# A change to a kernel

A Trainium2 kernel in raw Bass. Each change is traced through the code before it is run; then its result is given, and at the end why.

## The inputs

From the reference program:

~~~python
kernel_name = 'mk_hybrid_d2_jaxref_r8_5c1448'
~~~

The reference program's inputs, by name, type and shape:

~~~text
L0_attn_a_hidden_states: float32 [8, 256, 256]
L0_attn_a_q_a_w: float32 [192, 256]
L0_attn_a_q_a_ln_w: float32 [192]
L0_attn_a_q_b_w: float32 [3072, 192]
L0_attn_a_kv_a_w: float32 [128, 256]
L0_attn_a_kv_a_ln_w: float32 [64]
L0_attn_a_kv_b_w: float32 [4096, 64]
L0_attn_a_o_w: float32 [256, 2048]
L0_attn_b_Wq: float32 [256, 2048]
L0_attn_b_Wk: float32 [256, 2048]
L0_attn_b_Wv: float32 [256, 2048]
L0_attn_b_Wa: float32 [256, 16]
L0_attn_b_ba: float32 [16]
L0_attn_b_Wb: float32 [256, 16]
L0_attn_b_bb: float32 [16]
L0_attn_b_Wg: float32 [256, 2048]
L0_attn_b_Wo: float32 [2048, 256]
L0_attn_b_conv_q_w: float32 [2048, 1, 4]
L0_attn_b_conv_q_b: float32 [2048]
L0_attn_b_conv_k_w: float32 [2048, 1, 4]
L0_attn_b_conv_k_b: float32 [2048]
L0_attn_b_conv_v_w: float32 [2048, 1, 4]
L0_attn_b_conv_v_b: float32 [2048]
L0_attn_b_ln_w: float32 [128]
L0_attn_b_ln_b: float32 [128]
L0_ffn_weight: float32 [256, 256]
L0_ffn_bias: float32 [256]
L1_attn_a_Wq_a: float32 [256, 192]
L1_attn_a_q_norm_w: float32 [192]
L1_attn_a_Wq_b: float32 [192, 3072]
L1_attn_a_Wk_rope: float32 [256, 64]
L1_attn_a_Wkv_a: float32 [256, 64]
L1_attn_a_kv_norm_w: float32 [64]
L1_attn_a_Wkv_b: float32 [64, 4096]
L1_attn_a_Wo: float32 [2048, 256]
L1_attn_b_Wq: float32 [256, 256]
L1_attn_b_bq: float32 [256]
L1_attn_b_Wk: float32 [256, 256]
L1_attn_b_bk: float32 [256]
L1_attn_b_Wv: float32 [256, 256]
L1_attn_b_bv: float32 [256]
L1_attn_b_Wo: float32 [256, 256]
L1_attn_b_bo: float32 [256]
L1_ffn_ln1_w: float32 [256]
L1_ffn_ln2_w: float32 [256]
L1_ffn_Wq: float32 [256, 256]
L1_ffn_Wk: float32 [256, 256]
L1_ffn_Wv: float32 [256, 256]
L1_ffn_Wo: float32 [256, 256]
L1_ffn_A: float32 [256, 16]
L1_ffn_B: float32 [16, 1024]
L1_ffn_W_in_base: float32 [1024, 256]
L1_ffn_W_up_base: float32 [1024, 256]
L1_ffn_W_down: float32 [256, 1024]
~~~

## The kernel

This version passes the check below. Parts that the changes do not touch are left out, as marked.

~~~python
import concourse.bass as bass
from concourse import mybir
from collections import namedtuple
from contextlib import ExitStack
F32 = mybir.dt.float32
BF16 = mybir.dt.bfloat16
ALU = mybir.AluOpType
ACT = mybir.ActivationFunctionType
AX = mybir.AxisListType
P = 128
NB = 8
T = 256
# ... lines 13 to 21 left out
        self.per, self.base = per, 0
# ... lines 23 to 28 left out
class Core:
    def __init__(self, ctx, nc, ins):
        def sb(name, shape, dt=F32):
            return ctx.enter_context(nc.sbuf_tensor(name, shape, dt))
# ... lines 33 to 46 left out
        self.banks = ctx.enter_context(nc.psum_tensor("bank", [P, 8, 512], F32))
        self.bank = [self.banks[:, i] for i in range(8)]
# ... lines 49 to 73 left out
        columns = 1
# ... lines 75 to 81 left out
        self.core, self.ctx, self.name, self.prefix = core, ctx, name, prefix
# ... lines 83 to 230 left out
Opening = namedtuple("Opening", [
    "overlay_end", "set_up_pool", "set_up_dve", "xnT_pe", "xnT_act", "ab_pe", "ab_raw_act",
    "ab_act", "ab_dve", "gates_sp", "alpha_sp", "project_pe", "evacuate_act", "taps_dve",
    "sigmoid_act", "silu", "decay_dve", "last_dve", "kk_pe", "nT_dve", "n_pe", "n_act"])
def mla_sublayer(core, g, tern, call, following, opening):
# ... lines 236 to 248 left out
    with ExitStack() as ctx:
        def sb(name, shape, dt=F32):
            return ctx.enter_context(nc.sbuf_tensor(f"{tag}{name}", shape, dt))
# ... lines 252 to 301 left out
        sums = sb("sums", [P, 2, 2, NT])
# ... lines 303 to 312 left out
        b_prep, b_q, b_s, b_pT, b_o, b_y = (core.bank[0], core.bank[1], core.bank[3:5],
# ... lines 314 to 360 left out
        def ternary_copy_act(act, b):
# ... lines 362 to 366 left out
            nc.scalar.copy(ternary_xnT(b)[:].rearrange("p c t -> p (c t)"), ternary_bank(b)[:, :])\
# ... lines 368 to 417 left out
        def query_weights_pe(pe, half):
            pe.wait_ge(g.queries_in, queries_in)
            for c in range(2):
                rows = (P, QL1)[c]
                for j in range(8):
                    h = half * 8 + j
                    last = nc.tensor.matmul(core.bank[1 + 2 * half + c][0:rows, j * CL:(j + 1) * CL],
# ... lines 425 to 427 left out
        def query_weights_dve(dve):
            for half in range(2):
                for c, dst in ((0, wq0), (1, wq1)):
                    rows = (P, QL1)[c]
                    dve.wait_ge(g.wq_in_psum, 4 * call + 2 * half + c + 1)
                    nc.vector.tensor_copy(
                        dst[0:rows, half * 8:half * 8 + 8, 0:CL],
                        core.bank[1 + 2 * half + c][0:rows].rearrange("p (h c) -> p h c", h=8))\
# ... lines 436 to 455 left out
        def output_weights_act(act):
            if after_attention:
                act.wait_ge(tern.weight_step, WEIGHT_STEPS)
            for n, bank in enumerate(OUT_BANKS):
                act.wait_ge(g.w_out_in_psum, 4 * call + n + 1)
                nc.scalar.copy(w_out[:, 2 * n:2 * n + 2].rearrange("p a b -> p (a b)"),
# ... lines 462 to 525 left out
        def prep_early_act(act, it):
# ... lines 527 to 529 left out
            nc.scalar.copy(core.xnT[:].rearrange("p c t -> p (c t)"), b_prep[:, :])\
                .then_inc(core.xnT_ready.sem, 1)
        def prep_lat_act(act, it, tiles):
            for t in tiles:
# ... lines 534 to 537 left out
                nc.scalar.copy(lat[:, t], b_prep[:, 0:LAT]).then_inc(g.lat_ready.sem, 1)
# ... lines 539 to 558 left out
        def prep_late_act(act, it):
            half = (it + 1) % 2
            act.wait_ge(*g.latT_in_psum(it, 1))
            act.wait_ge(*g.scores_in_psum(it, 0))
            nc.scalar.copy(latT[:, half].rearrange("p a t -> p (a t)"), b_prep[:, :])\
                .then_inc(g.latT_ready.sem, 1)
            act.wait_ge(*g.latT_in_psum(it, 2))
            nc.scalar.copy(qT1[0:QL1, half], b_qT1).then_inc(g.latT_ready.sem, 1)
# ... lines 567 to 604 left out
        def abs_act(act, n):
            act.wait_ge(*g.q_in_psum(0, n + 1))
            act.wait_ge(*g.scores_in_psum(0, 2 * n - 2))
            nc.scalar.copy(q[0:CL, n % 2].rearrange("p j t -> p (j t)"), b_q[0:CL, :])\
# ... lines 609 to 620 left out
        def max_dve(dve, n, j):
# ... lines 622 to 624 left out
            for t, cols in enumerate((slice(0, P), slice(P, 3 * P))):
                last = masked_max_dve(core, probs[:, h % AHEAD, cols], b_s[j][:, cols], cols,
                                      nmax[:, h % AHEAD, t:t + 1])
            last.then_inc(g.max_ready.sem, 1)
        def exp_act(act, n, j):
# ... lines 630 to 633 left out
            for t, cols in enumerate((slice(0, P), slice(P, 3 * P))):
                own = probs[:, h % AHEAD, cols]
# ... lines 636 to 653 left out
        def transposed_act(act, n, j):
# ... lines 655 to 658 left out
            nc.scalar.copy(probsT[:, j, lo:hi], b_pT[j][:, lo:hi]).then_inc(g.probsT_ready.sem, 1)
# ... lines 660 to 693 left out
        def project_out_pe(pe, n):
# ... lines 695 to 698 left out
            for t in range(NT):
                last = nc.tensor.matmul(b_y[:, t * D:(t + 1) * D], oT[:, n % 2, t * P:(t + 1) * P],
# ... lines 701 to 703 left out
        def residual_dve(dve, it):
            dve.wait_ge(*g.y_done(it, PAIRS))
            xb = core.x[:, it].rearrange("p t d -> p (t d)")
            nc.vector.tensor_tensor(xb, xb, b_y[:, :], ALU.add).then_inc(core.x_updated.sem, 1)
# ... lines 708 to 710 left out
        with nc.Block() as block:
# ... lines 712 to 876 left out
            def _(act):
# ... lines 878 to 887 left out
                for n in range(PAIRS_ALL + 1):
# ... lines 889 to 904 left out
                    if last_slot == 1:
                        act.wait_ge(*g.lat_in_psum(NB - 2, NT))
                        act.wait_ge(tern.y_in_psum, NB - 2)
                        opening.xnT_act(act, 0, 0)
# ... lines 909 to 979 left out
GROUPS = H // GH
CHUNKS = GROUPS * NT
UNITS = NB * CHUNKS
ALL_GROUPS = NB * GROUPS
LEVELS = 6
STEPS = LEVELS + 2
HALF = P // 2
# ... lines 987 to 990 left out
MINUS_PLUS, PLUS_PLUS, TWICE = 0, HALF, 3 * HALF
class Delta:
    def __init__(self, ctx, core):
# ... lines 994 to 996 left out
        self.ab_raw = sem("ab_raw")
        self.beta_ready = sem("d_beta_ready")
        self.running_ready = sem("d_running_ready")
        self.gates_stored = sem("d_gates_stored")
        self.alpha_in = [sem("d_alpha0_in"), sem("d_alpha1_in")]
        self.running_in = sem("d_running_in")
        self.proj_in_psum, self.proj_out = sem("proj_in_psum"), sem("proj_out")
        self.tap_done, self.sigmoid_ready = sem("tap_done"), sem("sigmoid_ready")
        self.qkv_ready = sem("qkv_ready")
        self.decay_ready, self.last_ready = sem("decay_ready"), sem("d_last_ready")
        self.kk_in_psum, self.nT_ready = sem("kk_in_psum"), sem("nT_ready")
        self.qk_in_psum, self.pT_ready = sem("d_qk_in_psum"), sem("pT_ready")
        self.n_in_psum, self.n_ready = sem("n_in_psum"), sem("n_ready")
        self.v_in_psum, self.v_ready = sem("d_v_in_psum"), sem("d_v_ready")
        self.k_in_psum, self.k_ready = sem("d_k_in_psum"), sem("d_k_ready")
        self.kq_decayed = sem("kq_decayed")
        self.step_in_psum, self.step_out = sem("d_step_in_psum"), sem("d_step_out")
        self.y_in_psum, self.y_ready = sem("dy_in_psum"), sem("dy_ready")
        self.yw_ready = sem("yw_ready")
        self.state_in_psum, self.state_ready = sem("state_in_psum"), sem("state_ready")
        self.ks_in_psum, self.rhs_ready = sem("ks_in_psum"), sem("rhs_ready")
        self.o_in_psum, self.o_stats, self.o_mv = sem("do_in_psum"), sem("o_stats"), sem("o_mv")
        self.o_var, self.o_rstd, self.o_normal = sem("o_var"), sem("o_rstd"), sem("o_normal")
        self.oT_in_psum, self.oT_affine = sem("doT_in_psum"), sem("oT_affine")
        self.og_ready, self.out_done = sem("og_ready"), sem("out_done")
def delta_weights(core, ctx):
    w = Weights(core, ctx, "d", "d_")
    HW = H * P
    w.k, w.q, w.v, w.g = (w.load(n, [P, KC, HW]) for n in ("wk", "wq", "wv", "wg"))
    w.o = w.load("wo", [P, H, D])
    w.a, w.b = w.load("wa", [P, KC, H]), w.load("wb", [P, KC, H])
    w.bias_a, w.bias_b = w.load("ba", [H, 1]), w.load("bb", [1, H])
    w.taps = w.load("taps", [P, 3, H, TAPS])
    w.tap_bias = w.load("tap_bias", [P, 3, H])
    w.ln_w, w.ln_b = w.load("o_w", [P, 1]), w.load("o_b", [P, 1])
    return w
def need(eng, sem, count):
    if count > 0:
        eng.wait_ge(sem, count)
def delta_sublayer(core, mla, tern, w):
    nc, ins = core.nc, core.ins
    with ExitStack() as ctx:
        g = Delta(ctx, core)
        w_k, w_q, w_v, w_g, w_o, w_a, w_b = w.k, w.q, w.v, w.g, w.o, w.a, w.b
        b_a, b_b, taps, tap_bias, o_w, o_b = (w.bias_a, w.bias_b, w.taps, w.tap_bias, w.ln_w,
                                              w.ln_b)
        alpha_d = nc.dram_tensor("d_alpha_rows", (NB, H, T), F32).ap()
        running_d = nc.dram_tensor("d_running_rows", (NB, H, P + 1), F32).ap()
        lay = Overlay(nc)
        alphaT = lay("d_alphaT", [H, T])
        running = lay("d_running", [H, P + 1])
        zeros = lay("d_zeros", [H, P])
        beta = lay("d_beta", [P, 2, NT, H])
        nbeta = lay("d_nbeta", [P, 2, NT, H])
        g_decay = lay("d_g_decay", [P, GH, P + 1])
        raw, sigm = lay("d_raw", [P, 2, 2, T]), lay("d_sigm", [P, 2, 2, T])
        last_w = lay("d_last_w", [P, 2, GH])
        signs = lay("d_signs", [P, 5 * HALF], BF16)
        alpha = [lay("d_alpha0", [P, GH, P])]
        decay = [lay("d_decay0", [P, GH, P + 1])]
        nT0, n0 = [lay("d_nT0", [P, GH, P])], [lay("d_n0", [P, GH, P])]
# ... lines 1058 to 1064 stand in the diff
        def convolved(G, r):
            if G == 0:
                return (kT, qT, vT)[r // 2][0][:, 2 * (r % 2):2 * (r % 2) + 2]
            return acc[:, r % 3]
        def set_up_pool(pool):
            pool.wait_ge(*mla.v_ready(NB - 2, 1))
            nc.gpsimd.memset(zeros[:], 0.0)
            nc.gpsimd.memset(decay[0][:, :, 0:1], 0.0).then_inc(g.set_up, 1)
        def set_up_dve(dve):
            nc.vector.memset(running[:, 0:1], 1.0)
            for r in range(2):
                rows = slice(r * HALF, (r + 1) * HALF)
                for n, factor in enumerate((-1.0, 1.0, 1.0, 2.0, 2.0)):
                    nc.vector.tensor_scalar(signs[rows, n * HALF:(n + 1) * HALF],
                                            core.ident[rows, rows], factor, None, ALU.mult)
        def xnT_pe(pe, b, rounds):
            pe.wait_ge(*core.ln_out(ln_at(b), NT))
            need(pe, g.proj_out, rounds)
            transpose_tokens_pe(core, b_proj, core.xn, core.ln_out, ln_at(b))\
                .then_inc(core.xnT_in_psum.sem, 1)
        def xnT_act(act, b, rounds):
            act.wait_ge(*core.xnT_in_psum(ln_at(b), 1))
            need(act, g.proj_in_psum, rounds)
            need(act, g.ab_in_psum, b)
            nc.scalar.copy(core.xnT[:].rearrange("p c t -> p (c t)"), b_proj[:, :])\
                .then_inc(core.xnT_ready.sem, 1)
        def ab_pe(pe, b):
            bank = b_qk if b > 0 else b_proj
            if b == 0:
                w.wait(pe)
            pe.wait_ge(*core.xnT_ready(ln_at(b), 1))
            need(pe, g.v_ready, b * CHUNKS - 2)
            need(pe, g.pT_ready, b * CHUNKS - 2)
            for c in range(KC):
                nc.tensor.matmul(bank[0:H, 0:T], w_a[:, c], core.xnT[:, c], start=(c == 0),
                                 stop=(c == KC - 1))
            for t in range(NT):
                out = bank[:, T + t * H:T + (t + 1) * H]
                for c in range(KC):
                    nc.tensor.matmul(out, core.xnT[:, c, t * P:(t + 1) * P], w_b[:, c],
                                     start=(c == 0), stop=False)
                last = nc.tensor.matmul(out, core.ones_row[:, 0:P], b_b[:], start=False, stop=True)
            last.then_inc(g.ab_in_psum, 1)
        def ab_raw_act(act):
            act.wait_ge(g.ab_in_psum, 1)
            nc.scalar.copy(alphaT[:], b_proj[0:H, 0:T])
            nc.scalar.copy(beta[:, 0].rearrange("p t h -> p (t h)"), b_proj[:, T:T + NT * H])\
                .then_inc(g.ab_raw, 1)
        def ab_act(act, b):
            if b == 0:
                w.wait(act)
                act.wait_ge(g.ab_raw, 1)
            else:
                act.wait_ge(g.ab_in_psum, b + 1)
            need(act, g.gates_stored, 32 * b)
            need(act, g.running_ready, b)
            need(act, g.pT_ready, (b - 1) * CHUNKS)
            need(act, g.last_ready, (b - 1) * GROUPS)
            own = beta[:, b % 2].rearrange("p t h -> p (t h)")
            nc.scalar.activation(alphaT[:], b_qk[0:H, 0:T] if b > 0 else alphaT[:], ACT.Sigmoid,
                                 bias=b_a[:])
# ... lines 1126 to 1141 left out
        def alpha_sp(sp, u):
            b, grp, c = u // CHUNKS, (u // 2) % GROUPS, u % 2
# ... lines 1144 to 1168 left out
        def evacuate_act(act, q):
# ... lines 1170 to 1186 left out
            nc.scalar.copy(wide(raw[:, r % 2]), b_proj[:, :]).then_inc(g.proj_out, 1)
# ... lines 1188 to 1237 left out
        def last_dve(dve, u):
            G, h0, c, buf, tok = where(u)
            dve.wait_ge(g.decay_ready, u + 1)
            dve.wait_ge(g.ab_ready, u // CHUNKS + 1)
            need(dve, g.yw_ready, G - 1)
            nc.vector.tensor_tensor(last_w[:, buf], decay[u % 2][:, :, P],
                                    beta[:, (u // CHUNKS) % 2, 0, h0:h0 + GH], ALU.mult)\
# ... lines 1245 to 1254 left out
        def nT_dve(dve, u):
# ... lines 1256 to 1258 left out
            dve.wait_ge(g.beta_ready, u // CHUNKS + 1)
            if u == 1:
                dve.wait_ge(g.set_up, 2)
            need(dve, g.step_in_psum, STEPS * (u - 2) + 1)
            for j in range(GH):
                last = nc.vector.scalar_tensor_tensor(
                    out=nT0[u % 2][:, j], in0=b_kk[:, j * P:(j + 1) * P],
                    scalar=nbeta[:, (u // CHUNKS) % 2, c, h0 + j:h0 + j + 1],
# ... lines 1267 to 1274 left out
        def n_act(act, u):
            act.wait_ge(g.n_in_psum, u + 1)
            need(act, g.step_in_psum, STEPS * (u - 2) + LEVELS + 1)
            nc.scalar.copy(wide(n0[u % 2][:]), b_kk[:, :]).then_inc(g.n_ready, 1)
        def k_pe(pe, u):
            G, h0, c, buf, tok = where(u)
            need(pe, g.n_ready, min(u + 2, UNITS))
# ... lines 1282 to 1285 left out
        def k_act(act, u):
            G = u // 2
            act.wait_ge(g.k_in_psum, G + 1)
            need(act, g.state_in_psum, G)
            nc.scalar.copy(wide(k_tok[:]), b_kk[:, :]).then_inc(g.k_ready, 1)
        opening = Opening(
            lay.next, set_up_pool, set_up_dve, xnT_pe, xnT_act, ab_pe, ab_raw_act, ab_act, ab_dve,
# ... lines 1293 to 1295 left out
        def sb(name, shape, dt=F32):
            return ctx.enter_context(nc.sbuf_tensor(f"d_{name}", shape, dt))
# ... lines 1298 to 1301 left out
        nT0.append(sb("nT1", [P, GH, P]))
        n0.append(sb("n1", [P, GH, P]))
        for halves, name in ((kT, "kT1"), (qT, "qT1"), (vT, "vT1"), (gT, "gT1")):
            halves.append(sb(name, [P, GH, T]))
        pT, v_tok = (sb(n, [P, 2, GH, P]) for n in ("pT", "v_tok"))
        k_tok, kg, qg = (sb(n, [P, GH, P]) for n in ("k_tok", "kg", "qg"))
        power = sb("power", [P, 2, 3 * P])
        corner = sb("corner", [P, 2, P])
        tT = sb("tT", [P, 2, GH, P])
        y, state = sb("y", [P, GH, P]), sb("state", [P, GH, P])
        yw = rhs = sb("yw", [P, GH, P])
        o_st, o_mv = sb("o_st", [P, GH, 6]), sb("o_mv", [P, GH, 2])
        o_var, o_rs = sb("o_var", [P, GH]), sb("o_rs", [P, GH])
        o_n, oT, og = (sb(n, [P, GH, P]) for n in ("o_n", "oT", "og"))
        def v_pe(pe, u):
            G, h0, c, buf, tok = where(u)
            pe.wait_ge(g.qkv_ready, G * CONV + 6)
            need(pe, g.pT_ready, u)
            if u % CHUNKS == CHUNKS - 2 and u + 2 < UNITS:
                pe.wait_ge(g.ab_ready, u // CHUNKS + 2)
            elif u == 0:
                pe.wait_ge(g.ab_ready, 1)
            for j in range(GH):
                last = nc.tensor.transpose(b_qk[:, j * P:(j + 1) * P], vT[buf][:, j, tok],
                                           core.ident[:])
            last.then_inc(g.v_in_psum, 1)
        def v_act(act, u):
            act.wait_ge(g.v_in_psum, u + 1)
            need(act, g.y_in_psum, u - 1)
            need(act, g.rhs_ready, u // 2)
            nc.scalar.copy(wide(v_tok[:, u % 2]), b_qk[:, :]).then_inc(g.v_ready, 1)
        def qk_pe(pe, u):
            G, h0, c, buf, tok = where(u)
            pe.wait_ge(g.qkv_ready, G * CONV + 4)
            pe.wait_ge(g.v_ready, u + 1)
            for j in range(GH):
                last = nc.tensor.matmul(b_qk[:, j * P:(j + 1) * P], kT[buf][:, j, tok],
                                        qT[buf][:, j, tok], start=True, stop=True)
            last.then_inc(g.qk_in_psum, 1)
        def pT_dve(dve, u):
            G, h0, c, buf, tok = where(u)
            dve.wait_ge(g.qk_in_psum, u + 1)
            need(dve, g.o_in_psum, u - 1)
            for j in range(GH):
                last = nc.vector.scalar_tensor_tensor(
                    out=pT[:, u % 2, j], in0=b_qk[:, j * P:(j + 1) * P],
                    scalar=beta[:, (u // CHUNKS) % 2, c, h0 + j:h0 + j + 1],
                    in1=decay[u % 2][:, j, 1:P + 1], op0=ALU.mult, op1=ALU.mult)
            last.then_inc(g.pT_ready, 1)
        def kq_pool(pool, G):
            buf, tok = G % 2, slice(P, T)
            pool.wait_ge(g.running_in, 16 * (G + 1))
            pool.wait_ge(g.qkv_ready, G * CONV + 4)
            need(pool, g.ks_in_psum, G)
            need(pool, g.o_in_psum, 2 * G)
            nc.gpsimd.tensor_tensor(kg[:], kT[buf][:, :, tok], g_decay[:, :, 0:P], ALU.mult)\
                .then_inc(g.kq_decayed, 1)
            nc.gpsimd.tensor_tensor(qg[:], qT[buf][:, :, tok], g_decay[:, :, 1:P + 1], ALU.mult)\
                .then_inc(g.kq_decayed, 1)
        TILES = [(s, r) for r in range(2) for s in range(2)]
        half = lambda i: slice(i * HALF, (i + 1) * HALF)
# ... lines 1363 to 1369 stand in the diff
                            tile_position=(r * HALF, s * HALF), skip_group_check=True)
            def constant(lo, source, start):
                for s, r in TILES:
                    nc.tensor.matmul(lhsT=core.ident_bf[half(r), half(r)],
                                     rhs=signs[half(r), source:source + P], start=start, stop=False,
                                     **tile(s, r, lo, P))
            if l == 0:
                for pair in range(2):
                    constant(pair * P, MINUS_PLUS, pair == 0)
                constant(lo_a, PLUS_PLUS, False)
            elif l < LEVELS - 1:
                constant(lo_a, TWICE, True)
            for pair in range(2):
                lo_v, lo_t, lo_u = pair * P, pair * P + HALF, lo_a + pair * HALF
                def operands(s, r):
                    if l == 0:
                        j = 2 * pair + s
                        return (n0[u % 2][half(r), j, half(r)], nT0[u % 2][half(r), j, half(r)],
                                core.ident[half(r), half(r)])
                    return (power[half(r), s, lo_u:lo_u + HALF], power[half(r), s, lo_v:lo_t],
                            power[half(r), s, lo_t:lo_t + HALF])
                for s, r in TILES:
                    uT, v, t = operands(s, r)
                    if 0 < l < LEVELS - 2:
                        nc.tensor.matmul(lhsT=uT, rhs=power[half(r), s, lo_v:lo_v + P], start=False,
                                         stop=True, **tile(s, r, lo_v, P))
                    elif l == 0:
                        nc.tensor.matmul(lhsT=uT, rhs=v, start=False, stop=True,
                                         **tile(s, r, lo_v, HALF))
                    elif l == LEVELS - 2:
                        nc.tensor.matmul(lhsT=uT, rhs=t, start=False, stop=True,
                                         **tile(s, r, lo_t, HALF))
                    else:
                        last = nc.tensor.matmul(lhsT=uT, rhs=t, start=(pair == 0), stop=True,
                                                **tile(s, r, pair * P + s * HALF, HALF))
                if l == 0:
                    for s, r in TILES:
                        uT, v, t = operands(s, r)
                        nc.tensor.matmul(lhsT=uT, rhs=t, start=False, stop=True,
                                         **tile(s, r, lo_t, HALF))
                if l < LEVELS - 1:
                    for s, r in TILES:
                        uT, v, t = operands(s, r)
                        last = nc.tensor.matmul(lhsT=v, rhs=uT, start=False, stop=True,
                                                **tile(s, r, lo_u, HALF))
            last.then_inc(g.step_in_psum, 1)
        def step_act(act, u, l):
            act.wait_ge(g.step_in_psum, STEPS * u + l + 1)
            if l < LEVELS - 1:
                nc.scalar.copy(power[:], b_step[:, :, 0:3 * P]).then_inc(g.step_out, 1)
                return
            need(act, g.y_in_psum, u - 1)
            for i in range(2):
                heads = tT[half(i), u % 2, :, half(i)].rearrange("p (q s) t -> p s q t", s=2)
                last = nc.scalar.copy(
                    heads, b_step[half(i), :, 0:2 * P].rearrange("p s (q t) -> p s q t", q=2)
                    [:, :, :, half(i)])
            last.then_inc(g.step_out, 1)
        def corner_pe(pe, u):
            pe.wait_ge(g.step_out, STEPS * u + LEVELS)
            for j in range(GH):
                pair, c = j // 2, j % 2
                cols = slice(3 * P + pair * HALF, 3 * P + (pair + 1) * HALF)
                nc.tensor.matmul(b_step[half(c), 0, cols], tT[half(0), u % 2, j, half(0)],
                                 core.ident[half(0), half(0)], start=True, stop=True,
                                 tile_position=(0, c * HALF), skip_group_check=True)
                last = nc.tensor.matmul(b_step[half(c), 1, cols], n0[u % 2][half(1), j, half(0)],
                                        tT[half(1), u % 2, j, half(1)], start=True, stop=True,
                                        tile_position=(HALF, c * HALF), skip_group_check=True)
            last.then_inc(g.step_in_psum, 1)
        def corner_act(act, u):
            act.wait_ge(g.step_in_psum, STEPS * u + LEVELS + 1)
# ... lines 1442 to 1458 stand in the diff
            pe.wait_ge(g.step_out, STEPS * (e + 1))
            if c == 0:
                pe.wait_ge(g.v_ready, e + 1)
            else:
                pe.wait_ge(g.rhs_ready, e // 2 + 1)
            need(pe, g.y_ready, e)
            if e == 0:
                pe.wait_ge(g.set_up, 3)
            for j in range(GH):
                last = nc.tensor.matmul(b_y[:, j * P:(j + 1) * P], tT[:, e % 2, j],
                                        v_tok[:, 0, j] if c == 0 else rhs[:, j],
                                        start=True, stop=True)
            last.then_inc(g.y_in_psum, 1)
        def y_act(act, e):
            act.wait_ge(g.y_in_psum, e + 1)
            need(act, g.o_in_psum, e)
            need(act, g.yw_ready, (e + 1) // 2)
            nc.scalar.copy(wide(y[:]), b_y[:, :]).then_inc(g.y_ready, 1)
        def yw_dve(dve, e):
            G = e // 2
            dve.wait_ge(g.y_ready, e + 1)
            dve.wait_ge(g.last_ready, G + 1)
            need(dve, g.state_in_psum, G)
            for j in range(GH):
                last = nc.vector.tensor_scalar(yw[:, j], y[:, j], last_w[:, G % 2, j:j + 1], None,
                                               ALU.mult)
            last.then_inc(g.yw_ready, 1)
        def state_pe(pe, e):
            G = e // 2
            pe.wait_ge(g.yw_ready, G + 1)
            pe.wait_ge(g.k_ready, G + 1)
            for j in range(GH):
                last = nc.tensor.matmul(b_y[:, j * P:(j + 1) * P], k_tok[:, j], yw[:, j],
                                        start=True, stop=True)
            last.then_inc(g.state_in_psum, 1)
        def state_act(act, e):
            G = e // 2
            act.wait_ge(g.state_in_psum, G + 1)
            need(act, g.ks_in_psum, G)
            need(act, g.o_in_psum, 2 * G)
            nc.scalar.copy(wide(state[:]), b_y[:, :]).then_inc(g.state_ready, 1)
        def ks_pe(pe, e):
            G = e // 2
            pe.wait_ge(g.state_ready, G + 1)
            pe.wait_ge(g.kq_decayed, 2 * G + 2)
            for j in range(GH):
                last = nc.tensor.matmul(b_y[:, j * P:(j + 1) * P], kg[:, j], state[:, j],
                                        start=True, stop=True)
            last.then_inc(g.ks_in_psum, 1)
        def rhs_dve(dve, e):
            G = e // 2
            dve.wait_ge(g.ks_in_psum, G + 1)
            dve.wait_ge(g.v_ready, e + 2)
            need(dve, g.y_in_psum, e)
            nc.vector.tensor_tensor(wide(rhs[:]), wide(v_tok[:, 1]), b_y[:, :], ALU.subtract)\
                .then_inc(g.rhs_ready, 1)
        def o_pe(pe, e):
            G, c = e // 2, e % 2
            pe.wait_ge(g.y_ready, e + 1)
            pe.wait_ge(g.pT_ready, e + 1)
            need(pe, g.oT_affine, e)
# ... lines 1520 to 1559 left out
        def oT_act(act, e):
            act.wait_ge(g.oT_in_psum, e + 1)
            need(act, g.og_ready, e)
            nc.scalar.activation(wide(oT[:]), b_o[:, :], ACT.Identity, scale=o_w[:], bias=o_b[:])\
                .then_inc(g.oT_affine, 1)
        def og_pool(pool, e):
            G, h0, c, buf, tok = where(e)
            pool.wait_ge(g.oT_affine, e + 1)
# ... lines 1568 to 1571 left out
        def out_pe(pe, e):
            G, h0, c, buf, tok = where(e)
            first, final = e % CHUNKS < 2, e % CHUNKS >= CHUNKS - 2
            pe.wait_ge(g.og_ready, e + 1)
            if e % CHUNKS == 0:
                pe.wait_ge(*core.x_updated(e // CHUNKS, 0))
            for j in range(GH):
                last = nc.tensor.matmul(b_out[:, c * D:(c + 1) * D], og[:, j], w_o[:, h0 + j],
                                        start=(e % CHUNKS == 0 and j == 0),
                                        stop=(final and j == GH - 1), skip_group_check=True)
            last.then_inc(g.out_done, 1)
        def residual_dve(dve, b):
            dve.wait_ge(g.out_done, CHUNKS * (b + 1))
            xb = core.x[:, b].rearrange("p t d -> p (t d)")
            nc.vector.tensor_tensor(xb, xb, b_out[:, :], ALU.add).then_inc(core.x_updated.sem, 1)
        def rounds_of(u):
            q = (u // 2 + 1) * RPG + (u % 2) * 4
            return q if q < ALL_GROUPS * RPG else None
        with nc.Block() as block:
            @block.sync
            def _(sp):
                for u in range(UNITS - 1):
                    alpha_sp(sp, u + 1)
                    if u % CHUNKS == CHUNKS - 2 and u + 2 < UNITS:
                        gates_sp(sp, u // CHUNKS + 1)
            @block.tensor
            def _(pe):
                for u in range(UNITS + 1):
                    e, n, q = u - 1, u % CHUNKS, rounds_of(u)
                    live = u < UNITS
                    if live:
                        step_pe(pe, u, 0)
                    if e >= 0:
                        y_pe(pe, e)
                    if u + 1 < UNITS:
                        kk_pe(pe, u + 1)
                    if n == CHUNKS - 2 and u + 2 < UNITS:
                        ab_pe(pe, u // CHUNKS + 1)
                    if live:
                        step_pe(pe, u, 1)
                    if q is not None:
                        project_pe(pe, q)
                    if live:
                        step_pe(pe, u, 2)
                    if e >= 0:
                        o_pe(pe, e)
                        if e % 2 == 0:
                            state_pe(pe, e)
                    if live:
                        step_pe(pe, u, 3)
                    if q is not None:
                        project_pe(pe, q + 1)
                    if u + 1 < UNITS:
                        n_pe(pe, u + 1)
                    if live:
                        v_pe(pe, u)
                        step_pe(pe, u, 4)
                    if q is not None:
                        project_pe(pe, q + 2)
                    if live and u % 2 == 0:
                        k_pe(pe, u)
                    if e >= 0 and e % 2 == 0:
                        ks_pe(pe, e)
                    if live:
                        step_pe(pe, u, 5)
                    if e >= 0:
                        oT_pe(pe, e)
                    if live:
                        qk_pe(pe, u)
# ... lines 1641 to 1652 stand in the diff
                for u in range(UNITS + 1):
                    e, n, G = u - 1, u % CHUNKS, u // 2
                    ahead = G + 1 if G + 1 < ALL_GROUPS and u < UNITS else None
                    if u + 1 < UNITS:
                        decay_dve(dve, u + 1)
                        if u % 2 == 1:
                            last_dve(dve, u + 1)
                    if u % 2 == 1 and ahead is not None:
                        taps_dve(dve, ahead, 3)
                    if e >= 0 and e % 2 == 0:
                        yw_dve(dve, e)
                    if n == 1 and u > 1:
                        residual_dve(dve, u // CHUNKS - 1)
                    if u + 1 < UNITS:
                        nT_dve(dve, u + 1)
                    if u % 2 == 0 and ahead is not None:
                        taps_dve(dve, ahead, 0)
                    if n == CHUNKS - 2 and u + 2 < UNITS:
                        ab_dve(dve, u // CHUNKS + 1)
                    if e >= 0:
                        o_stats_dve(dve, e)
                    if e >= 0 and u % 2 == 0:
                        o_normal_dve(dve, e)
                    if ahead is not None:
                        taps_dve(dve, ahead, 1 if u % 2 == 0 else 4)
                    if e >= 0 and u % 2 == 1:
                        o_normal_dve(dve, e)
                    if u % 2 == 0 and ahead is not None:
                        silu(dve, ahead, 0)
                    if e >= 0 and e % 2 == 0:
                        rhs_dve(dve, e)
                    if ahead is not None:
                        taps_dve(dve, ahead, 2 if u % 2 == 0 else 5)
                    if u < UNITS:
                        pT_dve(dve, u)
                    if u % 2 == 0 and ahead is not None:
                        silu(dve, ahead, 1)
                    if n == 3 and u + 5 < UNITS:
                        ln_stats_dve(core, dve, ln_at(u // CHUNKS + 1), u // CHUNKS + 1)
                    if n == 4 and u + 4 < UNITS:
                        ln_normalize_dve(core, dve, ln_at(u // CHUNKS + 1), u // CHUNKS + 1)
                residual_dve(dve, NB - 1)
            @block.scalar
            def _(act):
                for u in range(UNITS + 1):
                    e, n, G, q = u - 1, u % CHUNKS, u // 2, rounds_of(u)
                    live, odd = u < UNITS, u % 2
                    ahead = G + 1 if G + 1 < ALL_GROUPS and live else None
                    if live:
                        step_act(act, u, 0)
                    if e >= 0:
                        y_act(act, e)
                    if odd and ahead is not None:
                        sigmoid_act(act, ahead, 2)
                    if not odd and u < UNITS:
                        sigmoid_act(act, G, 5)
                    if n == CHUNKS - 2 and u + 2 < UNITS:
                        ab_act(act, u // CHUNKS + 1)
                    if live:
                        step_act(act, u, 1)
                    if q is not None:
                        evacuate_act(act, q)
                    if live:
                        step_act(act, u, 2)
                    if e >= 0 and e % 2 == 0:
                        state_act(act, e)
                    if live:
                        step_act(act, u, 3)
                    if q is not None:
                        evacuate_act(act, q + 1)
                    if u + 1 < UNITS:
                        n_act(act, u + 1)
                    if live:
                        v_act(act, u)
                        step_act(act, u, 4)
                    if ahead is not None:
                        sigmoid_act(act, ahead, 3 if odd else 0)
# ... lines 1730 to 1737 stand in the diff
                    if ahead is not None:
# ... lines 1739 to 1750 stand in the diff
                pool.wait_ge(g.set_up, 2)
                nc.gpsimd.memset(tT[half(1), :, :, half(0)], 0.0).then_inc(g.set_up, 1)
                pool.wait_ge(g.set_up, 3)
                for u in range(UNITS + 1):
                    e, n, G = u - 1, u % CHUNKS, u // 2
                    ahead = G + 1 if G + 1 < ALL_GROUPS and u < UNITS else None
                    if u % 2 == 0 and u < UNITS:
                        silu(pool, G, 5)
                    if u % 2 == 1 and ahead is not None:
                        silu(pool, ahead, 2)
                    if e >= 0:
                        o_rstd_pool(pool, e)
                    if u % 2 == 0 and u < UNITS:
                        kq_pool(pool, G)
                    if u % 2 == 1 and ahead is not None:
                        silu(pool, ahead, 3)
                    if e >= 0:
                        og_pool(pool, e)
                    if u % 2 == 1 and ahead is not None:
                        silu(pool, ahead, 4)
                    if n == 3 and u + 5 < UNITS:
                        ln_rstd_pool(core, pool, ln_at(u // CHUNKS + 1))
        core.ln_ran(NB - 1)
HD = D // H
GS = 4
SETS = H // GS
ROUNDS = 2
FF = 1024
FC = FF // P
HIDDEN_STEPS = FC
VW = 32
FFN, ROTARY = "F", "R"
ORDER = ([(FFN, b) for b in range(5)] +
         [item for b in range(3) for item in ((ROTARY, b), (FFN, 5 + b))] +
         [item for b in range(4) for item in ((ROTARY, 3 + b), (FFN, b))] +
         [(ROTARY, 7)] + [(FFN, b) for b in range(4, NB)])
ITEMS = len(ORDER)
SLOTS = ITEMS * SETS
RANK = [sum(kind == ORDER[j][0] for kind, _ in ORDER[:j]) for j in range(ITEMS)]
F_ITEMS = [j for j in range(ITEMS) if ORDER[j][0] == FFN]
LATE = SLOTS - 12
RATE = 1.3
STEPS_DEEP = 4
TOKENS_DEEP = 8
MOD_DEEP = 6
OT_DEEP = 4
def closing_jobs():
    jobs, waiting, credit, s = {}, [], 0.0, 0
    while s <= SLOTS or waiting:
        if s % SETS == 0 and 0 < s <= SLOTS:
            j = s // SETS - 1
            kind = ORDER[j][0]
            waiting += [(kind, j, n) for n in range(HIDDEN_STEPS if kind == FFN else 1)]
        credit = min(credit + (RATE if s < LATE else 2.0), 2.99) if waiting else 1.0
        here = []
        while waiting and credit >= 1.0 and len(here) < 2 and (not here or waiting[0][1] == here[0][1]):
            here.append(waiting.pop(0))
            credit -= 1.0
        if here:
            jobs[s] = here
# ... lines 1811 to 1858 left out
def small_stream(core, wf, wr, out):
    nc = core.nc
    with ExitStack() as ctx:
        def sb(name, shape, dt=F32):
            return ctx.enter_context(nc.sbuf_tensor(f"s_{name}", shape, dt))
# ... lines 1864 to 1881 left out
        heads, b_side, b_step, b_y = (core.banks[:, 0:GS], core.bank[7],
# ... lines 1883 to 1978 left out
        def xnT_act(act, j):
            act.wait_ge(*core.xnT_in_psum(j - 1, 1))
            old = j - TOKENS_DEEP
            if is_ffn(old):
                need(act, g.gate_up_in_psum, HIDDEN_STEPS * (RANK[old] + 1))
            need(act, g.qk_in_psum, ROUNDS * (old + 1))
            nc.scalar.copy(xT[:, j % TOKENS_DEEP].rearrange("p c t -> p (c t)"), b_side[:, :])\
                .then_inc(core.xnT_ready.sem, 1)
# ... lines 1987 to 1995 left out
        def v_evacuate(eng, j):
# ... lines 1997 to 1999 left out
            if is_ffn(j):
                last = nc.scalar.copy(v[:, j % 2, :, :, 0:HD], values)
# ... lines 2002 to 2021 left out
        def qk_act(act, j, r_):
            need(act, g.qk_in_psum, ROUNDS * j + r_ + 1)
            own_rows_act(act, j, r_, b_side[:, 0:T])
            nc.scalar.copy(qk[:, j % 2, r_, 1], b_side[:, T:2 * T]).then_inc(g.qk_ready, 1)
# ... lines 2026 to 2095 left out
        def side_act(act, j, k):
# ... lines 2097 to 2100 left out
            elif -1 <= j < ITEMS - 1:
                if k == 1:
                    xnT_act(act, j + 1)
# ... lines 2104 to 2116 left out
        def scores_pe(pe, s):
# ... lines 2118 to 2121 left out
            for cols, tok, keys in ((slice(0, P), slice(0, P), P),
                                    (slice(P, 3 * P), slice(P, T), T)):
                for i in range(GS):
                    rows = slice(32 * i, 32 * (i + 1))
                    last = nc.tensor.matmul(heads[:, i, cols], qm[rows, j % 2, k // 2, k % 2, tok],
                                            qk[rows, j % 2, k // 2, 1, 0:keys],
                                            start=(cols.start == 0), stop=True, tile_position=(32 * i, 0),
                                            skip_group_check=True)
            last.then_inc(g.scores_in_psum, 1)
        def max_dve(dve, s, members_):
            need(dve, g.scores_in_psum, s + 1)
            need(dve, g.probsT_in_psum, GS * (s - 1))
            for i in members_:
                for t, cols in ((0, slice(0, P)), (1, slice(P, 3 * P))):
                    masked_max_dve(core, probs[:, s % 2, i, cols], heads[:, i, cols], cols,
                                   nmax[:, s % 2, t, i:i + 1]).then_inc(g.max_ready, 1)
        def exp_act(act, s):
            for i in range(GS):
                for t, cols in ((0, slice(0, P)), (1, slice(P, 3 * P))):
                    need(act, g.max_ready, 2 * (GS * s + i) + t + 1)
                    own = probs[:, s % 2, i, cols]
# ... lines 2143 to 2145 left out
        def transposes_pe(pe, s):
            for i in range(GS):
                need(pe, g.probs_ready, GS * s + i + 1)
                for n in range(3):
                    last = nc.tensor.transpose(heads[:, i, n * P:(n + 1) * P],
                                               probs[:, s % 2, i, n * P:(n + 1) * P], core.ident[:])
                last.then_inc(g.probsT_in_psum, 1)
        def copy_act(act, s):
            need(act, g.pv_in_psum, s)
            for i in (0, 2):
                need(act, g.probsT_in_psum, GS * s + i + 1)
                nc.scalar.copy(probsT[:, i], heads[:, i, 0:SCORE_COLS]).then_inc(g.copied_act, 1)
        def copy_dve(dve, s):
            need(dve, g.pv_in_psum, s)
            for i in (1, 3):
                need(dve, g.probsT_in_psum, GS * s + i + 1)
                nc.vector.tensor_copy(probsT[:, i], heads[:, i, 0:SCORE_COLS])\
# ... lines 2163 to 2183 left out
        def oT_dve(dve, s):
            j, k = s // SETS, s % SETS
            cols = slice(HD * (k % 2), HD * (k % 2 + 1))
# ... lines 2187 to 2191 left out
            nc.vector.tensor_tensor(blocks(scaled[:])[:, :, cols], blocks(turned[:])[:, :, 0:HD],
# ... lines 2193 to 2201 left out
        def out_pe(pe, j):
            need(pe, g.oT_ready, 2 * (j + 1))
            need(pe, g.residual_done, j)
            for c in range(KC):
                for t in range(NT):
                    last = nc.tensor.matmul(b_y[:, t * D:(t + 1) * D],
# ... lines 2208 to 2230 left out
        def gate_up_pe(pe, j, step):
            f = HIDDEN_STEPS * RANK[j] + step
            need(pe, g.act_ready, f - 1)
            for n, w in enumerate((wf.w_up, wf.w_in)):
                for c in range(KC):
                    nc.tensor.matmul(b_step[f % 2][:, n * T:(n + 1) * T],
# ... lines 2237 to 2239 left out
        def modulate_pe(pe, j, step):
            f = HIDDEN_STEPS * RANK[j] + step
            need(pe, g.modh_ready, RANK[j] + 1)
            nc.tensor.matmul(b_step[f % 2][:, T:2 * T], wf.b[:, step * P:(step + 1) * P],
                             modh[:, RANK[j] % MOD_DEEP], start=False, stop=True,
                             skip_group_check=True).then_inc(g.gate_up_in_psum, 1)
        def gate_act(act, j, step):
# ... lines 2247 to 2249 left out
            nc.scalar.activation(gate_t[:, f % 2], b_step[f % 2][:, T:2 * T], ACT.Tanh, scale=0.5)\
                .then_inc(g.gate_tanh, 1)
        def hidden_dve(dve, j, step):
# ... lines 2253 to 2255 left out
            nc.vector.scalar_tensor_tensor(out=silu[:, f % 2], in0=gate_t[:, f % 2], scalar=1.0,
                                           in1=b_step[f % 2][:, T:2 * T], op0=ALU.add,
# ... lines 2258 to 2262 left out
            nc.vector.tensor_tensor(hidden[:, f % STEPS_DEEP], silu[:, f % 2], b_step[f % 2][:, 0:T],
                                    ALU.mult).then_inc(g.act_ready, 1)
        def down_pe(pe, j, step):
# ... lines 2266 to 2269 left out
            for t in range(NT):
                last = nc.tensor.matmul(b_y[:, t * D:(t + 1) * D],
# ... lines 2272 to 2275 left out
        def residual_dve(dve, j):
# ... lines 2277 to 2279 left out
            nc.vector.scalar_tensor_tensor(out=xb, in0=b_y[:, :], scalar=0.5 if is_ffn(j) else 1.0,
# ... lines 2281 to 2409 left out
        core = Core(ctx, nc, ins)
# ... lines 2411 to 2516 left out
~~~

## The check

Each version is built for the chip and then run in the instruction-level simulator with its race detector on. The run must end, and the outputs must be finite and agree with the reference within bounds. A version can fail by a data race, a semaphore race, a deadlock, NaN or inf, wrong values, a read of memory that it has not written, or a refusal by the build. The simulator fills memory that was never written with NaN and refuses most reads of bytes that still belong to an earlier tile.

## Change 1, to the kernel above

~~~diff
--- before.py
+++ after.py
@@ -1058,7 +1058,7 @@
         kT, qT, vT, gT = ([lay(f"d_{n}0", [P, GH, T])] for n in ("kT", "qT", "vT", "gT"))
         b_proj, b_kk, b_y, b_o, b_qk, b_out = (core.bank[0], core.bank[1], core.bank[4],
                                                core.bank[5], core.bank[6], core.bank[7])
-        b_step = core.banks[:, 2:4]
+        b_step, b_join = core.banks[:, 2:4], core.banks[:, 4:6]
         wide = lambda ap: ap.rearrange("p h t -> p (h t)")
         def ln_at(b):
             return b - 2 if b > 0 else DELTA_AT
@@ -1363,7 +1363,7 @@
         def step_pe(pe, u, l):
             if l == 0:
                 pe.wait_ge(g.n_ready, u + 1)
-            need(pe, g.step_out, STEPS * u + l)
+            need(pe, g.step_out, STEPS * u + l if l > 0 else STEPS * u - 1)
             lo_a = 2 * P
             def tile(s, r, lo, width):
                 return dict(out=b_step[half(s), r, lo:lo + width],
@@ -1442,17 +1442,20 @@
             nc.scalar.copy(corner[:], b_step[:, :, 3 * P:4 * P]).then_inc(g.step_out, 1)
         def join_pe(pe, u):
             pe.wait_ge(g.step_out, STEPS * u + LEVELS + 1)
+            need(pe, g.y_ready, u)
+            need(pe, g.oT_affine, u)
+            need(pe, g.rhs_ready, (u + 1) // 2 if u % 2 == 1 else 0)
             for j in range(GH):
                 pair, c = j // 2, j % 2
                 cols = half(pair)
-                last = nc.tensor.matmul(b_step[half(0), c, cols], corner[half(c), 0, cols],
+                last = nc.tensor.matmul(b_join[half(0), c, cols], corner[half(c), 0, cols],
                                         corner[half(c), 1, cols], start=True, stop=True,
                                         tile_position=(c * HALF, 0), skip_group_check=True)
             last.then_inc(g.step_in_psum, 1)
         def join_act(act, u):
             act.wait_ge(g.step_in_psum, STEPS * (u + 1))
             heads = tT[half(0), u % 2, :, half(1)].rearrange("p (q s) t -> p s q t", s=2)
-            nc.scalar.copy(heads, b_step[half(0), :, 0:P].rearrange("p s (q t) -> p s q t", q=2))\
+            nc.scalar.copy(heads, b_join[half(0), :, 0:P].rearrange("p s (q t) -> p s q t", q=2))\
                 .then_inc(g.step_out, 1)
         def y_pe(pe, e):
             c = e % 2
@@ -1641,12 +1644,12 @@
                         corner_pe(pe, u)
                     if q is not None:
                         project_pe(pe, q + 3)
-                    if live:
-                        join_pe(pe, u)
                     if e >= 0:
                         out_pe(pe, e)
                     if n == CHUNKS - 3 and u + 3 < UNITS:
                         xnT_pe(pe, u // CHUNKS + 1, q + 4)
+                    if live:
+                        join_pe(pe, u)
             @block.vector
             def _(dve):
                 taps_dve(dve, 0, CONV - 1)
@@ -1730,8 +1733,6 @@
                     if q is not None:
                         evacuate_act(act, q + 2)
                     if live:
-                        if not odd:
-                            k_act(act, u)
                         step_act(act, u, 5)
                     if e >= 0:
                         oT_act(act, e)
@@ -1739,12 +1740,14 @@
                         sigmoid_act(act, ahead, 4 if odd else 1)
                     if live:
                         corner_act(act, u)
+                        if not odd:
+                            k_act(act, u)
                     if q is not None:
                         evacuate_act(act, q + 3)
+                    if n == CHUNKS - 3 and u + 3 < UNITS:
+                        xnT_act(act, u // CHUNKS + 1, q + 4)
                     if live:
                         join_act(act, u)
-                    if n == CHUNKS - 3 and u + 3 < UNITS:
-                        xnT_act(act, u // CHUNKS + 1, q + 4)
             @block.gpsimd
             def _(pool):
                 nc.gpsimd.memset(decay[1][:, :, 0:1], 0.0).then_inc(g.set_up, 1)
~~~

### Trace

1. The hunks in order.
 - `b_join = core.banks[:, 4:6]` aliases bank 4 (`b_y`) and bank 5 (`b_o`).
 - `step_pe` at l=0 waits for `step_out` of STEPS*u-1 in place of STEPS*u.
 - `join_pe` adds waits on `y_ready`, `oT_affine` and `rhs_ready`, and writes `b_join`; `join_act` reads `b_join`.
 - On PE, `join_pe` moves behind `out_pe` and `xnT_pe`.
 - On ACT, `k_act` moves from before `step_act(u, 5)` to after `corner_act`, and `xnT_act` moves before `join_act`.

2. Counts. STEPS = 8. Per unit, `step_out` rises by six `step_act`, one `corner_act`, one `join_act`, all on ACT. For u=1, l=0 the wait is 7, which is `corner_act(0)`. For u=63 it is 503, which is `corner_act(62)`. For u=0 the value is -1 and `need` emits nothing.

3. Does the weaker wait expose banks 2 and 3? `step_pe(u, 0)` writes them; their last readers are `step_act(u-1, 5)` and `corner_act(u-1)`, both inside count 8u-1. `join_act` now reads banks 4 and 5 only. The operands of level 0 are `n0`, `nT0`, `ident` and `signs`, none written by `join_act`. `corner` is rewritten by `corner_act(u)`, which waits for `step_in_psum` 8u+7, beyond the 8u of `join_pe(u-1)`.

4. Bank 4 before `join_pe(u)`, with e=u-1. Any e has `y_pe(e)` read by `y_act(e)`, giving `y_ready` = u, which is waited for. For e even, `state_pe` and `ks_pe` also write bank 4. With u=1 the wait is `rhs_ready` 1, `rhs_dve(0)`; `ks_pe` itself waited for `state_ready`, so `state_act` is done. With u=2 (e odd) neither runs, and the earlier `rhs_dve` was waited for at u=1. With u=63, `rhs_ready` 32 is what e=62 gives.

5. Bank 5. `o_pe(e)` and `oT_pe(e)` write it; the final reader is `oT_act(e)`, which raises `oT_affine` to e+1 = u. That wait stands in `join_pe`. The statistics readers precede the transposes, which consume the normalized result; part of those lines is left out.

6. After the join: does a new write hit banks 4 or 5 while `join_act` reads? The next write to bank 4 is `y_pe(u)`, with `pe.wait_ge(g.step_out, STEPS * (e + 1))`, which is `join_act(u)`. `o_pe(u)` follows it in the PE queue and additionally waits for `y_ready`. `step_pe(u+1, 0)` goes to other banks, so an overlap with `join_act` is no bank collision.

7. Row tiles: c=0 at rows 0 writes bank 4, c=1 at rows 64 writes bank 5, so two row tiles never share a bank, the case the Trainium skill's PSUM page warns of. `step_pe` puts r into banks 2 and 3 likewise. `start=True` clears written bits in banks 4 and 5, but no accumulation there is open: `oT_affine`, `y_ready` and `rhs_ready` show earlier groups consumed.

8. Removed ordering from `k_act`: formerly `step_act(u, 5)` implied bank 1 had been read. `kk_pe(u+2)` is in iteration u+1, after `y_pe(u)`, whose wait covers `join_act(u)`; `k_act(u)` stands ahead of that on ACT, and the skill's TensorE page calls ACT strict FIFO. `state_pe` waits for `k_ready` directly. `k_tok` keeps its `state_in_psum` wait.

9. Deadlock? In unit u, PE waits in `out_pe` for `og_pool(e)`, which needs `oT_act(e)`, earlier on ACT than `join_act`. At e=8b, with CHUNKS taken as 8, `x_updated` comes from `residual_dve`, placed early on DVE and after `out_done` of the former unit. `xnT_pe` needs `proj_out` q+4, from `evacuate_act(q+3)`, ahead of both moved calls. `xnT_act` needs `xnT_pe`, which precedes `join_pe`. `rhs_dve(e)` needs `v_act(u)`, also earlier. `k_act` needs `k_pe(u)`, issued before level 5. None needs join(u).

10. Semaphore order: `step_in_psum` is raised only by PE, join(u) before level 0 of u+1, and matmuls complete in order. `join_act` waits for at least 8(u+1); an early 8(u+1)+1 still implies the join finished.

11. `tT` overwrite: `step_act(u, 5)` waits for `y_in_psum` u-1, so `y_pe(u-2)` has read that half. At u=0 no delta writer of banks 4 and 5 has run; the boundary from the previous block lies in left-out lines.

12. The riskiest access is the join in banks 4 and 5; the three added waits close it before, and `y_pe`'s `step_out` wait after. No fault was found, so a pass is expected, with residual doubt over unseen `kk_pe` and `o_pe` lines.

Verdict before the run: it passes the check (chance of passing: 88 in 100).

### Result

The version passed the check. It also gave the right result on a Trainium2 chip.

## Why change 1 passed

A near version failed with a data race:

~~~text
PsumBankConflict: PSUM bank conflict (core 0): PE WRITE(bank) and the earlier PE WRITE(bank) both use PSUM bank 4, partitions 0-31, and nothing orders them: the earlier instruction is PE instruction #1854 and engine PE is only synchronized with PE instructions through #1849. PSUM collision: two Tensor Engine matmuls from different row tiles (stationary operands at SBUF partitions 0 and 64, tiling mode 64x64) write the same PSUM bank quadrant (partitions 0-63 and 0-63) without ordering. The PE array runs different row tiles of one tiling mode concurrently; on trn2 this is NRT error 1004 (PSUM_COLLISION) at 4 or more fp32 columns per matmul and silently wrong sums at 1-2 columns.
[cut]
~~~

From that version to this one:

~~~diff
--- before.py
+++ after.py
@@ -1059,5 +1059,5 @@
         b_proj, b_kk, b_y, b_o, b_qk, b_out = (core.bank[0], core.bank[1], core.bank[4],
                                                core.bank[5], core.bank[6], core.bank[7])
-        b_step = core.banks[:, 2:4]
+        b_step, b_join = core.banks[:, 2:4], core.banks[:, 4:6]
         wide = lambda ap: ap.rearrange("p h t -> p (h t)")
         def ln_at(b):
@@ -1444,10 +1444,10 @@
             pe.wait_ge(g.step_out, STEPS * u + LEVELS + 1)
             need(pe, g.y_ready, u)
+            need(pe, g.oT_affine, u)
             need(pe, g.rhs_ready, (u + 1) // 2 if u % 2 == 1 else 0)
             for j in range(GH):
                 pair, c = j // 2, j % 2
                 cols = half(pair)
-                out = b_y[half(0), c * P + pair * HALF:c * P + (pair + 1) * HALF]
-                last = nc.tensor.matmul(out, corner[half(c), 0, cols],
+                last = nc.tensor.matmul(b_join[half(0), c, cols], corner[half(c), 0, cols],
                                         corner[half(c), 1, cols], start=True, stop=True,
                                         tile_position=(c * HALF, 0), skip_group_check=True)
@@ -1456,5 +1456,5 @@
             act.wait_ge(g.step_in_psum, STEPS * (u + 1))
             heads = tT[half(0), u % 2, :, half(1)].rearrange("p (q s) t -> p s q t", s=2)
-            nc.scalar.copy(heads, b_y[half(0), 0:2 * P].rearrange("p (s q t) -> p s q t", s=2, q=2))\
+            nc.scalar.copy(heads, b_join[half(0), :, 0:P].rearrange("p s (q t) -> p s q t", q=2))\
                 .then_inc(g.step_out, 1)
         def y_pe(pe, e):
@@ -1735,6 +1735,4 @@
                     if live:
                         step_act(act, u, 5)
-                        if not odd:
-                            k_act(act, u)
                     if e >= 0:
                         oT_act(act, e)
@@ -1743,4 +1741,6 @@
                     if live:
                         corner_act(act, u)
+                        if not odd:
+                            k_act(act, u)
                     if q is not None:
                         evacuate_act(act, q + 3)
~~~

The riskiest place is `join_pe`. Its matmuls use `tile_position=(c * HALF, 0)`, so c=0 and c=1 are different row tiles that run back to back with no wait between them. The Trainium skill's PSUM page says that different row tiles must not write one bank at the same time, and the message states the same rule. What keeps it is the output `b_join[half(0), c, cols]` with `b_join = core.banks[:, 4:6]`: c=0 lands in bank 4 and c=1 in bank 5.

The near version wrote `b_y[half(0), c * P + pair * HALF:...]`, which only moves c along columns of bank 4. Its message names bank 4 and stationary operands at SBUF partitions 0 and 64, which are the two values of `c * HALF`; the pair is likely two neighbouring matmuls of one `join_pe`.

Bank 5 brings a new duty. `need(pe, g.oT_affine, u)` holds the join until `oT_act(u-1)` has read `b_o`. The waits on `y_ready` and `rhs_ready` free bank 4. Afterwards `y_pe(u)` waits for `STEPS * (e + 1)`, which is `join_act(u)`, before bank 4 is written again, and `o_pe(u)` follows it on PE.

The trace in hindsight. The forecast was right. Step 7 decided it: row tile 0 goes to bank 4 and row tile 64 to bank 5, exactly what the near version lacked. Steps 4 to 6 close the reuse of both banks; the recount gives `rhs_ready` 1 at u=1 and 32 at u=63, and 503 for the relaxed wait.



Step 9 assumed CHUNKS is 8, and u=63 as the last unit rests on the same unprinted H. Steps 5, 8 and 11 leaned on left-out lines of `o_pe`, `kk_pe` and the block boundary. The pass settles those doubts for the simulator; the chip's right result was a separate run.

To carry over. Then check that every earlier reader of each borrowed bank is waited for.
